# A change to a kernel

A Trainium2 kernel in raw Bass. Each change is traced through the code before it is run; then its result is given, and at the end why.

## The inputs

From the reference program:

~~~python
kernel_name = 'mk_perceiver_d4_seqx_r8_05fcd3'
~~~

The reference program's inputs, by name, type and shape:

~~~text
x: float32 [16, 64, 128]
ctx_1024: float32 [16, 1601, 128]
mask_BxS2_bk1: bool [16, 1601]
L0_xattn_Wq: float32 [128, 512]
L0_xattn_Wkv: float32 [128, 1024]
L0_xattn_Wo: float32 [512, 128]
L0_xattn_ln_x_g: float32 [128]
L0_xattn_ln_x_b: float32 [128]
L0_xattn_ln_l_g: float32 [128]
L0_xattn_ln_l_b: float32 [128]
L0_xattn_ln_o_g: float32 [128]
L0_xattn_ln_o_b: float32 [128]
L0_attn_Wq: float32 [64, 128]
L0_attn_Wk: float32 [64, 128]
L0_attn_Wv: float32 [128, 128]
L0_attn_Wog: float32 [128, 128]
L0_attn_Wi: float32 [8, 128]
L0_attn_bi: float32 [8]
L0_attn_Wf: float32 [8, 128]
L0_attn_bf: float32 [8]
L0_attn_ln_w: float32 [128]
L0_attn_ln_b: float32 [128]
L0_attn_Wout: float32 [128, 128]
L0_ffn_Wg: float32 [128, 8]
L0_ffn_W1: float32 [8, 128, 256]
L0_ffn_b1: float32 [8, 256]
L0_ffn_W2: float32 [8, 256, 128]
L0_ffn_b2: float32 [8, 128]
L1_xattn_W_q: float32 [128, 1024]
L1_xattn_W_k: float32 [128, 1024]
L1_xattn_W_v: float32 [128, 1024]
L1_xattn_W_o: float32 [1024, 128]
L1_xattn_b_o: float32 [128]
L1_attn_Wq: float32 [128, 128]
L1_attn_Wk: float32 [128, 128]
L1_attn_fc1_w: float32 [16, 1]
L1_attn_fc1_b: float32 [16]
L1_attn_fc2_w: float32 [128, 16]
L1_attn_fc2_b: float32 [128]
L1_ffn_w12: float32 [8, 512, 128]
L1_ffn_w3: float32 [8, 128, 256]
L1_ffn_gate_w: float32 [8, 128]
L2_xattn_Wq: float32 [128, 128]
L2_xattn_bq: float32 [128]
L2_xattn_Wk: float32 [128, 128]
L2_xattn_bk: float32 [128]
L2_xattn_Wv: float32 [128, 128]
L2_xattn_bv: float32 [128]
L2_attn_ln1_g: float32 [128]
L2_attn_ln1_b: float32 [128]
L2_attn_qkv_w: float32 [384, 128]
L2_attn_proj_w: float32 [128, 128]
L2_attn_proj_b: float32 [128]
L2_attn_pre_w: float32 [16, 16]
L2_attn_pre_b: float32 [16]
L2_attn_post_w: float32 [16, 16]
L2_attn_post_b: float32 [16]
L2_attn_ln2_g: float32 [128]
L2_attn_ln2_b: float32 [128]
L2_attn_fc1_w: float32 [512, 128]
L2_attn_fc1_b: float32 [512]
L2_attn_lnh_g: float32 [512]
L2_attn_lnh_b: float32 [512]
L2_attn_fc2_w: float32 [128, 512]
L2_attn_fc2_b: float32 [128]
L2_attn_gamma1: float32 [128]
L2_attn_gamma2: float32 [128]
L2_ffn_Wg: float32 [128, 8]
L2_ffn_bg: float32 [8]
L2_ffn_W1: float32 [8, 128, 512]
L2_ffn_b1: float32 [8, 512]
L2_ffn_W2: float32 [8, 512, 128]
L2_ffn_b2: float32 [8, 128]
L3_xattn_gamma_x: float32 [128]
L3_xattn_beta_x: float32 [128]
L3_xattn_gamma_l: float32 [128]
L3_xattn_beta_l: float32 [128]
L3_xattn_Wq: float32 [128, 512]
L3_xattn_Wkv: float32 [128, 1024]
L3_xattn_Wo: float32 [512, 128]
L3_attn_Wq_down: float32 [128, 1024]
L3_attn_Wk_down: float32 [128, 1024]
L3_attn_Wv_down: float32 [128, 1024]
L3_attn_Wq_up_c: float32 [64, 4]
L3_attn_Wq_up_e: float32 [64, 4]
L3_attn_Wk_up_c: float32 [64, 4]
L3_attn_Wk_up_e: float32 [64, 4]
L3_attn_Wv_up: float32 [64, 8]
L3_attn_Wc: float32 [128, 128]
L3_ffn_wf: float32 [128, 128]
L3_ffn_uf: float32 [128, 128]
L3_ffn_bf: float32 [128]
L3_ffn_wi: float32 [128, 128]
L3_ffn_ui: float32 [128, 128]
L3_ffn_bi: float32 [128]
L3_ffn_wc: float32 [128, 128]
L3_ffn_uc: float32 [128, 128]
L3_ffn_bc: float32 [128]
L3_ffn_wo: float32 [128, 128]
L3_ffn_uo: float32 [128, 128]
L3_ffn_bo: float32 [128]
L3_ffn_in_c: float32 [128]
~~~

## The kernel

This version passes the check below. Parts that the changes do not touch are left out, as marked.

~~~python
from contextlib import ExitStack
import numpy as np
import concourse.bass as bass
from concourse import mybir
ALU = mybir.AluOpType
ACT = mybir.ActivationFunctionType
AX = mybir.AxisListType.X
F32 = mybir.dt.float32
F32R = mybir.dt.float32r
BF16 = mybir.dt.bfloat16
U8 = mybir.dt.uint8
P = 128
# ... lines 13 to 16 left out
TOKENS = BATCHES * SEQ
# ... lines 18 to 53 left out
def over_tiles(ap, tiles):
    return ap.unsqueeze(1).to_broadcast([ap.shape[0], tiles, ap.shape[1]])
# ... lines 56 to 140 left out
def column_attention_stage(core, name, w, heads, scale, normed=False, first_loads=None):
    nc, lat = core.nc, core.lat
# ... lines 143 to 145 left out
    HALF = 8
# ... lines 147 to 157 left out
    WIDE = D + 1
# ... lines 159 to 193 left out
    with ExitStack() as ctx, ExitStack() as before_batches, ExitStack() as before_sums:
# ... lines 195 to 234 left out
        turned_bank, spare = s.ps("turned_bank", [P, BANK]), s.ps("spare", [P, BANK])
        first_banks = {("context", 0): spare[:], ("context", 3): turned_bank[:], ("queries", 0): acc[:, 0], ("queries", 1): acc[:, 1],
# ... lines 237 to 347 left out
        def _(pe):
            lane = Lane([spare], spare_full, spare_free)
# ... lines 350 to 365 left out
            def fill():
                if lane.count():
                    pe.wait_ge(spare_free, lane.count())
                return spare
# ... lines 370 to 466 left out
            def unit(u):
                for n, step in enumerate(STEPS):
# ... lines 469 to 492 left out
                    if job is None:
# ... lines 494 to 529 left out
                unit(u)
            pe.wait_ge(spare_free, lane.count())
# ... lines 532 to 537 stand in the diff
            if normed:
                normalize_act(nc, act, core.eps(EPS_5), TILES, stats, var_ready, std_ready, 1)
# ... lines 540 to 582 left out
            def take():
                act.wait_ge(spare_full, lane.count() + 1)
                lane.next()
                return spare
# ... lines 587 to 623 left out
            def unit(u):
                for n, step in enumerate(STEPS):
# ... lines 626 to 644 left out
                    if job is None:
# ... lines 646 to 707 left out
        def _(dve):
            lane, splits = Lane([spare], spare_full, spare_free), Lane([spare], spare_full, spare_free)
            if normed:
                normalize_twice_dve(nc, dve, y[:], lat[:], square[:], stats, var_ready, std_ready, 1)
            else:
                normalize_halves_dve(nc, dve, y[:], lat[:], square[:], stats, var_ready, std_ready, 0, y_ready)
# ... lines 714 to 730 left out
            def split_context(b, c):
                hi_rounded()
                emptied(split_chunk(b, c, spare))
            def split_queries(pair, q):
                hi_rounded()
                emptied(split_asked(pair, q, spare[:]))
# ... lines 737 to 770 left out
            def keep_sums(u):
                dve.wait_ge(sums_done, u + 1)
                sums = acc[:, :, 0:2 * WIDE].rearrange("p a (j d) -> p a j d", d=WIDE)
                nc.vector.reciprocal(rinv[:], sums[:, :, :, D])
                dve.drain()
                for a in range(2):
                    kept = nc.vector.tensor_tensor(mixed[:, 2 * a:2 * a + 2, :], sums[:, a, :, 0:D], over_last(rinv[:, a, :], D), ALU.mult)
# ... lines 778 to 802 left out
            def finish(job):
                if job[0] == "mixed":
                    dve.wait_ge(spare_full, lane.count() + 1)
                    of_g, of = job[1], job[2]
                    emptied(nc.vector.tensor_copy(mixedT[:, of // 2 % 2, HALF * of_g:HALF * (of_g + 1), of % 2, :],
                                                  spare[:].rearrange("p (h i) -> p h i", i=SEQ)))
# ... lines 809 to 827 left out
            def unit(u, job):
                for n, step in enumerate(STEPS):
# ... lines 830 to 833 left out
                    for k in step:
                        if u < UNITS:
                            see_tile(u, k)
                        if k == step.start and job is not None:
# ... lines 838 to 877 left out
            if normed:
# ... lines 879 to 886 left out
                nc.vector.tensor_tensor(lat[:], lat[:], y[:], ALU.add)
            else:
                nc.vector.tensor_tensor(lat[:], lat[:], turned, ALU.add)
def rotary_attention_stage(core, name, w, heads, scale):
    nc, lat = core.nc, core.lat
# ... lines 892 to 898 left out
    WIDE, OWN = KEYS + 2, SEQ + 2
# ... lines 900 to 906 left out
    HALF = KT // 2
# ... lines 908 to 911 left out
    BETWEEN = {0: {1: "queries"}, 1: {1: 0, 2: 1}, 2: {1: 2, 2: 3}, 3: {2: "output"}}
    PARTS = [[(q[0], len(q), P)] if q[-1] < CT - 1 else [(CT - 1, 1, TAIL), (CT, 1, OWN)] for q in QUADS]
    with ExitStack() as ctx, ExitStack() as before_batches:
# ... lines 915 to 942 left out
        score = s.ps("score", [P, 4 * BANK])
        bank_a = s.ps("bank_a", [P, BANK])
        bank_p = [s.ps(f"bank_p{i}", [P, BANK]) for i in range(2)]
        sums = s.ps("sums", [P, BANK])
# ... lines 947 to 957 left out
        first_banks = (bank_a, sums, score[:, 2 * BANK:3 * BANK], score[:, 3 * BANK:4 * BANK])
# ... lines 959 to 966 left out
        def lanes():
            return {"A": Lane([bank_a], a_full, a_free), "P": Lane(bank_p, projected_full, crossed_ready)}
# ... lines 969 to 1022 left out
        def _(pe):
# ... lines 1024 to 1059 left out
                filled("P", nc.tensor.matmul(bank, wk_hi[:, t, :], lo, start=False, stop=True))
            def scores(pair, parity, t, first=False):
# ... lines 1062 to 1066 left out
                for c, (c0, n) in enumerate(CHUNKS):
                    pe.wait_ge(keys_turned, NC * tile + c + 1)
                    mm = nc.tensor.matmul(score[:, c0:c0 + n], queries[:, pair % 2, parity, t * P:(t + 1) * P],
# ... lines 1070 to 1080 left out
            def sum_context(pair, parity, group, tiles, turned):
# ... lines 1082 to 1088 left out
                for k in tiles:
                    n = tile_of_keys[k][1]
                    mm = nc.tensor.matmul(sums[:, 0:GCOLS], rows[0:n, parity, k, :], probT[0:n, group, k, :],
# ... lines 1092 to 1101 left out
            def batch(pair, parity, first=False, last=False):
                before, after = preceding(pair, parity, 0)[0:2], following(pair, parity, R - 1)[0:2]
                turned = lane["A"].count()
                for t in range(R):
# ... lines 1106 to 1109 left out
                    for j in range(len(QUADS)):
                        sums, between = not (first and back), BETWEEN[t].get(j)
# ... lines 1112 to 1120 left out
                        if sums:
# ... lines 1122 to 1128 left out
                        elif between is not None and not last:
                            turn_context(*after, between)
                        if sums and behind:
# ... lines 1132 to 1146 left out
            def first_context(c):
# ... lines 1148 to 1152 left out
                for k in range(c0 // P, -(-(c0 + n) // P)):
                    size = tile_of_keys[k][1]
# ... lines 1155 to 1163 stand in the diff
                project(0, 0, 0, c)
            pe.wait_ge(w_loaded, LOADS)
# ... lines 1166 to 1185 left out
            pe.wait_ge(a_free, lane["A"].count())
            pe.wait_ge(exp_done, BATCHES * R)
# ... lines 1188 to 1193 stand in the diff
            normalize_act(nc, act, core.eps(EPS_5), TILES, stats, var_ready, std_ready, 1)
            normalize_act(nc, act, core.eps(EPS_5), TILES, stats, var_ready, std_ready, 2)
# ... lines 1196 to 1226 left out
            def exps(pair, parity, t):
                which = slice(t % 2, t % 2 + 1)
                act.wait_ge(peak_ready, tile_number(pair, parity, t) + 1)
                nc.scalar.activation(prob[:, t % 2, 0:KEYS], score[:, 0:KEYS], ACT.Exp, bias=neg_peak[:, which], scale=scale,
# ... lines 1231 to 1241 left out
            def keep_sums(pair, parity, group):
                act.wait_ge(sums_done, (pair * 2 + parity) * GROUPS + group + 1)
                nc.scalar.copy(mixed[:, group * 4:(group + 1) * 4, parity, :], sums[:, 0:GCOLS].rearrange("p (h i) -> p h i", i=SEQ))\
# ... lines 1245 to 1247 left out
            def batch(pair, parity, first=False, last=False):
                before, after = preceding(pair, parity, 0)[0:2], following(pair, parity, R - 1)[0:2]
                for t in range(R):
# ... lines 1251 to 1255 left out
                    for j in range(len(QUADS)):
# ... lines 1257 to 1273 left out
                        elif between is not None and not last:
# ... lines 1275 to 1297 left out
            keep_turned_act(nc, act, yT, (score[:, 0:BANK], score[:, BANK:2 * BANK]), y_turned, 1, yT_kept)
# ... lines 1299 to 1385 left out
        def _(dve):
# ... lines 1387 to 1400 left out
            def maximum(pair, parity, t):
                tile, which = tile_number(pair, parity, t), t % 2
                for h, (c0, n) in enumerate(HALVES):
                    dve.wait_ge(score_half, 2 * tile + h + 1)
                    nc.vector.tensor_reduce(peak[:, h:h + 1], score[:, c0:c0 + n], AX, ALU.max)
# ... lines 1406 to 1420 left out
            normalize_twice_dve(nc, dve, y[:], lat[:], square[:], stats, var_ready, std_ready, 1)
# ... lines 1422 to 1447 left out
            nc.vector.tensor_tensor(lat[:], lat[:], score[:, 0:TOKENS].rearrange("p (t d) -> p t d", d=D), ALU.add)
def single_head_stage(core, name, w, opening):
    nc, lat = core.nc, core.lat
# ... lines 1451 to 1458 left out
    with ExitStack() as ctx:
# ... lines 1460 to 1473 left out
        score = s.ps("score", [P, 4 * BANK])
        lane_bank = [s.ps(f"lane{i}", [P, BANK]) for i in range(3)]
        sums = s.ps("sums", [P, BANK])
# ... lines 1477 to 1489 left out
        first_banks = (score[:, 2 * BANK:3 * BANK], score[:, 3 * BANK:4 * BANK], sums[:])
        def lanes():
            return {"A": Lane(lane_bank[0:2], act_full, act_free), "D": Lane(lane_bank[2:3], dve_full, dve_free)}
# ... lines 1493 to 1511 left out
        def _(pe):
            lane = lanes()
            pe.wait_ge(w_loaded, opening.W_LOADS)
            for n, source in enumerate((wq, wk)):
                turn = nc.tensor.transpose(score[:, n * P:(n + 1) * P], source[:], core.ident[:])
# ... lines 1517 to 1531 left out
            turn_tiles_pe(nc, pe, core.ident[:], y[:], lane_bank[0:2], y_ready, 1, y_turned, by_halves=True)
            pe.wait_ge(w_kept, 1)
            nc.tensor.matmul(score[:, BANK:BANK + D], wT[:, 0, :], wT[:, 1, :], start=True, stop=True)
            nc.tensor.matmul(score[:, BANK + D:BANK + D + 1], wT[:, 1, :], bq[:], start=True, stop=True)\
# ... lines 1536 to 1563 left out
            def scores(pair, first=False):
                if not first:
                    pe.wait_ge(exp_done, pair)
                for c, (c0, n) in enumerate(CHUNKS):
                    for h in range(2):
                        mm = nc.tensor.matmul(score[h * SEQ:(h + 1) * SEQ, c0:c0 + n], queries[:, h * SEQ:(h + 1) * SEQ],
# ... lines 1570 to 1580 left out
            def sum_context(pair, parity, tiles, turned, first=False):
# ... lines 1582 to 1586 left out
                for k in tiles:
                    n = tile_of_keys[k][1]
                    for h in range(2):
                        mm = nc.tensor.matmul(sums[h * SEQ:(h + 1) * SEQ, 0:D], probT[0:n, k, h * SEQ:(h + 1) * SEQ],
# ... lines 1591 to 1618 left out
            turn_tiles_pe(nc, pe, core.ident[:], mixed[:], lane_bank[0:2], sums_kept, PAIRS, mixed_turned)
            pe.wait_ge(exp_done, PAIRS)
            pe.wait_ge(mixedT_kept, 2)
# ... lines 1622 to 1627 stand in the diff
            def keep_first(n):
                h, c = ALL_CTX[n]
# ... lines 1630 to 1637 left out
            nc.scalar.copy(wT[:].rearrange("p n d -> p (n d)"), score[:, 0:2 * P]).then_inc(w_kept, 1)
            for n in range(len(ALL_CTX) - 2, len(ALL_CTX)):
                keep_first(n)
            keep_turned_act(nc, act, yT, lane_bank[0:2], y_turned, 1, yT_kept)
            act.wait_ge(w_turned, 2)
            nc.scalar.copy(fold_qk[:], score[:, BANK:BANK + D])
            nc.scalar.copy(query_bias[:], score[:, BANK + D:BANK + D + 1]).then_inc(w_kept, 1)
# ... lines 1645 to 1657 left out
            def exps(pair):
                act.wait_ge(peak_ready, pair + 1)
                nc.scalar.activation(prob[:], score[:, 0:CTX], ACT.Exp, bias=neg_peak[:], scale=SCALE, accum_out=rsum[:])\
                    .then_inc(exp_done, 1)
            def keep_sums(pair):
                act.wait_ge(sums_done, pair + 1)
                nc.scalar.copy(mixed[:, bass.ds(pair, 1), :].rearrange("p a d -> p (a d)"), sums[:, 0:D]).then_inc(sums_kept, 1)
# ... lines 1665 to 1689 left out
            keep_turned_act(nc, act, mixedT, lane_bank[0:2], mixed_turned, 1, mixedT_kept)
# ... lines 1691 to 1715 left out
        def _(dve):
            lane = lanes()
            normalize_halves_dve(nc, dve, y[:], lat[:], square[:], stats, var_ready, std_ready, 0, y_ready)
# ... lines 1719 to 1729 left out
            def maximum(pair):
                for h, (c0, n) in enumerate(HALVES):
                    dve.wait_ge(score_half, 2 * pair + h + 1)
                    nc.vector.tensor_reduce(peak[:, h:h + 1], score[:, c0:c0 + n], AX, ALU.max)
# ... lines 1734 to 1762 left out
            nc.vector.tensor_tensor(lat[:], lat[:], over_tiles(bv_rows[:], TILES), ALU.add)
            dve.drain()
            dve.wait_ge(out_done, 1)
            nc.vector.tensor_tensor(lat[:], lat[:], score[:, 0:TOKENS].rearrange("p (t d) -> p t d", d=D), ALU.add)
def top2_mask_dve(nc, dve, prob, rank, low, mask, work):
# ... lines 1768 to 1770 left out
    for source, chosen in ((prob, first), (rest, mask)):
# ... lines 1772 to 1781 left out
        if chosen is first:
# ... lines 1783 to 1786 left out
def moe_stage(core, name, kind, wg, w1, b1, w2, b2, bg=None, load_next=None):
    nc, lat = core.nc, core.lat
    E = 8
    swiglu = kind == "swiglu"
    H = w2.shape[2] if swiglu else w1.shape[2]
    C = H // P
    WIDE = (2 if swiglu else 1) * H
    with ExitStack() as ctx:
# ... lines 1795 to 1811 left out
        if swiglu:
# ... lines 1813 to 1816 left out
        else:
# ... lines 1818 to 1821 left out
            if bg is not None:
                bg_sb = s.sb("bg", [P, E])
        hid = [s.ps(f"hid{i}", [P, TOKENS]) for i in range(2)]
        mix = s.ps("mix", [P, TILES, D])
        aux = [s.ps(f"aux{i}", [P, BANK]) for i in range(2)]
# ... lines 1827 to 1841 left out
        def _(sp):
            if swiglu:
# ... lines 1844 to 1850 left out
            else:
# ... lines 1852 to 1854 left out
                if bg is not None:
# ... lines 1856 to 1863 left out
                if load_next is not None:
                    load_next(sp)
# ... lines 1866 to 1871 stand in the diff
                turn = nc.tensor.transpose(aux[t // 4][:, (t % 4) * D:(t % 4 + 1) * D], y[:, t, :], core.ident[:])
# ... lines 1873 to 1875 left out
            def turn_weights(e):
# ... lines 1877 to 1882 left out
                for c in range(WIDE // P):
                    turn = nc.tensor.transpose(aux[0][:, c * P:(c + 1) * P], w1_rows[:, e, c, :], core.ident[:])
                turn.then_inc(w_turned, 1)
                pe.wait_ge(w2_loaded[min(e, 1)], 16)
                for c in range(C):
                    turn = nc.tensor.transpose(aux[1][:, c * P:(c + 1) * P], w2_rows[:, e, c * P:(c + 1) * P], core.ident[:])
                turn.then_inc(w_turned, 1)
# ... lines 1890 to 1895 stand in the diff
                                         start=True, stop=True)
            score.then_inc(logits_done, 1)
            if swiglu:
# ... lines 1899 to 1906 left out
            def expert_hidden(e):
                pe.wait_ge(w_split, e + 1)
                for c in range(C):
                    j = e * C + c
                    if swiglu:
                        for half in range(2):
                            if j:
                                pe.wait_ge(h_ready, 2 * (j - 1) + half + 1)
                            hidden_half(hid[0], e, c * P, half)
                            hidden_half(hid[1], e, H + c * P, half)
                    else:
                        if j >= 2:
                            pe.wait_ge(h_ready, j - 1)
                        for half in range(2):
                            hidden_half(hid[j % 2], e, c * P, half)
            def expert_out(e):
                if swiglu:
# ... lines 1924 to 1933 left out
                for t in range(TILES):
                    for c in range(C):
# ... lines 1936 to 1941 stand in the diff
            for e in range(E):
                if e == 1 and not swiglu:
                    pe.wait_ge(gate_ready, 1)
                    for t in range(TILES):
                        turn = nc.tensor.transpose(aux[t // 4][0:E, (t % 4) * P:(t % 4 + 1) * P], gate[:, t, :],
# ... lines 1947 to 1950 left out
                if swiglu and e + 2 < E:
                    turn_weights(e + 2)
                expert_out(e)
            if not swiglu:
                pe.wait_ge(gateT_ready, 1)
                pe.wait_ge(mix_used, E)
# ... lines 1957 to 1962 stand in the diff
                for e in range(E):
# ... lines 1964 to 1969 left out
        def _(act):
            normalize_halves_act(nc, act, core.eps(EPS_5), TILES, square, stats, var_ready, std_ready, 0)
            def keep_weights(e):
                act.wait_ge(w_turned, 2 * e + 1)
                nc.scalar.copy(w1_hi[:, e, :], aux[0][:, 0:WIDE]).then_inc(w_rounded, 1)
                act.wait_ge(w_turned, 2 * e + 2)
                nc.scalar.copy(w2_sb[:, e].rearrange("p c d -> p (c d)"), aux[1][:, 0:C * P]).then_inc(w2_kept, 1)
            act.wait_ge(y_turned, 1)
            nc.scalar.copy(yT_hi[:, 0:BANK], aux[0][:]).then_inc(yT_rounded, 1)
            act.wait_ge(yT_ready, 1)
            nc.scalar.copy(yT_hi[:, BANK:2 * BANK], aux[1][:]).then_inc(yT_rounded, 1)
            if swiglu:
                act.wait_ge(wg_turned, 1)
                nc.scalar.copy(wg_sb[:], hid[0][:, 0:E]).then_inc(wg_kept, 1)
# ... lines 1984 to 1986 left out
            def hidden_of(e):
                for c in range(C):
                    j = e * C + c
                    if swiglu:
                        for half in range(2):
# ... lines 1992 to 1994 left out
                            nc.scalar.activation(silu[:, half, :], hid[0][:, half * BANK:(half + 1) * BANK], ACT.Silu)\
                                .then_inc(silu_done, 1)
                    else:
# ... lines 1998 to 2000 left out
                        nc.scalar.activation(hT[:, e % 2, c, :], hid[j % 2][:],
                                             ACT.Relu if kind == "relu" else ACT.Gelu,
                                             bias=b1_sb[:, e, c:c + 1]).then_inc(h_ready, 1)
            if not swiglu:
                act.wait_ge(bias_loaded, 16 * E)
            for e in range(E):
                hidden_of(e)
                if swiglu and e + 1 < E:
                    keep_weights(e + 1)
                if e == 1 and not swiglu:
                    act.wait_ge(gate_turned, 1)
                    for half in range(2):
                        last = nc.scalar.copy(gateT[:, half * BANK:(half + 1) * BANK], aux[half][0:E, :])
                    last.then_inc(gateT_ready, 1)
        @block.vector
        def _(dve):
            normalize_halves_dve(nc, dve, y[:], lat[:], square[:], stats, var_ready, std_ready, 0, y_ready)
            dve.wait_ge(y_turned, 2)
            nc.vector.tensor_copy(yT[:, BANK:2 * BANK], aux[1][:]).then_inc(yT_ready, 1)
            dve.wait_ge(yT_rounded, 1)
            nc.vector.tensor_copy(yT[:, 0:BANK], aux[0][:]).then_inc(yT_ready, 1)
            for half in range(2):
                part = slice(half * BANK, (half + 1) * BANK)
                dve.wait_ge(yT_rounded, half + 1)
                nc.vector.tensor_tensor(yT_lo[:, part], aux[half][:], yT_hi[:, part], ALU.subtract).then_inc(yT_split, 1)
            scores = logits.rearrange("p (t e) -> p t e", e=E)
            peak, total = norm[:, 0, :], norm[:, 1, :]
            def split_weights(e):
                dve.wait_ge(w_rounded, e + 1)
                nc.vector.tensor_tensor(w1_lo[:, e, :], aux[0][:, 0:WIDE], w1_hi[:, e, :], ALU.subtract).then_inc(w_split, 1)
            def take_logits():
                dve.wait_ge(logits_done, 1)
                if bg is not None:
# ... lines 2034 to 2040 left out
            def mask_and_sum():
                dve.wait_ge(exp_done, 1)
                if swiglu:
# ... lines 2044 to 2049 left out
                nc.vector.tensor_tensor(gate[:] if swiglu else prob[:], prob[:], over_last(total, E), ALU.mult)
# ... lines 2051 to 2066 left out
            def gate_products(e, c):
                j = e * C + c
                for half in range(2):
# ... lines 2070 to 2074 left out
                    nc.vector.tensor_tensor(hT[:, e % 2, c, part], hid[1][:, part], silu[:, half, :], ALU.mult).then_inc(h_ready, 1)
# ... lines 2076 to 2088 left out
            if swiglu:
# ... lines 2090 to 2100 left out
            for e in range(E):
                if swiglu and e + 1 < E:
# ... lines 2103 to 2106 left out
                mix_in(e)
            if not swiglu:
# ... lines 2109 to 2114 stand in the diff
        if by_halves and t == 4:
            pe.wait_ge(ready, ready_at + 1)
# ... lines 2117 to 2119 left out
def keep_turned_act(nc, act, out, banks, turned, turned_at, kept, scale=None, bias=None):
    for half in range(len(banks)):
        act.wait_ge(turned, turned_at + half)
        dst = out[:, half * BANK:(half + 1) * BANK]
        if scale is None:
# ... lines 2125 to 2129 left out
def mlstm_stage(core, name, w):
    nc, lat = core.nc, core.lat
    NH, DQK, DV, CAP = 8, 8, 16, 15.0
    PAIRS, HALF, WITH_SUM = TILES, P // 2, DV + 1
    QD = NH * DQK
    AT_K, AT_V, AT_I, WIDE = QD, 2 * QD, 2 * QD + NH * DV, 2 * QD + NH * DV + 2 * NH
    with ExitStack() as ctx:
# ... lines 2137 to 2163 left out
        bank = [s.ps(f"bank{i}", [P, BANK]) for i in range(8)]
# ... lines 2165 to 2184 left out
        def _(sp):
# ... lines 2186 to 2192 left out
                sp.dma_start(dst[:], w[src]).then_inc(out_w_loaded, 16)
            sp.dma_start(gain[:], w["ln_w"].partition_broadcast(P)).then_inc(late_loaded, 16)
# ... lines 2195 to 2200 stand in the diff
            for rows in (wq_rows, wk_rows, wv_rows, wi_rows, wf_rows):
                n = rows.shape[0]
# ... lines 2203 to 2220 left out
            pe.wait_ge(out_w_loaded, 16 * 2)
# ... lines 2222 to 2227 stand in the diff
            turn.then_inc(gates_turned, 1)
            pe.wait_ge(out_w_kept, 1)
            for t in range(TILES):
# ... lines 2231 to 2236 stand in the diff
                                           core.ident[0:HALF, 0:HALF])
# ... lines 2238 to 2256 left out
            def sums(p):
# ... lines 2258 to 2267 left out
            for p in range(PAIRS):
                shifts(p)
                scores(p)
                if p >= 2:
# ... lines 2272 to 2283 stand in the diff
            keep_turned_act(nc, act, yT, bank[0:2], y_turned, 1, yT_kept)
# ... lines 2285 to 2317 left out
            def keep_sums(p):
                act.wait_ge(num_done, p + 1)
                for h in range(2):
                    for b in range(2):
                        sums = num_bank[p % 2][h * HALF:(h + 1) * HALF, 0:2 * NH * WITH_SUM]
                        kept = nc.scalar.copy(num[b * HALF:(b + 1) * HALF, p, :, h, :],
                                              sums.rearrange("r (j b h v) -> r j b h v", b=2, h=2, v=WITH_SUM)[:, :, b, h, :])
# ... lines 2325 to 2349 left out
        def _(dve):
            normalize_halves_dve(nc, dve, y[:], lat[:], square[:], stats, var_ready, std_ready, 0, y_ready)
# ... lines 2352 to 2429 left out
            for half in range(2):
                part = lat[:, 4 * half:4 * half + 4, :]
                nc.vector.tensor_tensor(part, part, bank[4 + half][:].rearrange("p (t d) -> p t d", d=D), ALU.add)
def causal_exp_stage(core, name, w):
    nc, lat = core.nc, core.lat
    INNER = 16
    with ExitStack() as ctx:
# ... lines 2437 to 2457 left out
        bank = [s.ps(f"bank{i}", [P, BANK]) for i in range(6)]
# ... lines 2459 to 2470 left out
        def _(sp):
            for dst, src in ((rows[:, 0, :], w["Wq"]), (rows[:, 1, :], w["Wk"]), (fc2_rows[:], w["fc2_w"]),
# ... lines 2473 to 2475 left out
                             (fc2_b[:], w["fc2_b"].partition_broadcast(P))):
# ... lines 2477 to 2482 stand in the diff
            nc.tensor.transpose(bank[3][0:INNER, 0:D], fc2_rows[:], core.ident[:]).then_inc(w_turned, 1)
# ... lines 2484 to 2486 left out
            for t in range(TILES):
                mm = nc.tensor.matmul(bank[2 + t // 2][:, (t % 2) * 2 * D:(t % 2 + 1) * 2 * D], yT[:, t * P:(t + 1) * P],
# ... lines 2489 to 2515 stand in the diff
            act.wait_ge(w_turned, 1)
# ... lines 2517 to 2535 left out
        def _(dve):
            normalize_halves_dve(nc, dve, y[:], lat[:], square[:], stats, var_ready, std_ready, 0, y_ready)
# ... lines 2538 to 2561 left out
            nc.vector.tensor_tensor(lat[:], lat[:], over_tiles(fc2_b[:], TILES), ALU.add)
            dve.drain()
            for h in range(2):
                part = lat[:, 4 * h:4 * h + 4, :]
                nc.vector.tensor_tensor(part, part, bank[4 + h][:].rearrange("p (t d) -> p t d", d=D), ALU.add)
def projected_mlp_stage(core, name, w):
    nc, lat = core.nc, core.lat
    HID = 512
    C = HID // P
    with ExitStack() as ctx:
# ... lines 2572 to 2581 left out
        hid = s.sb("hid", [P, TILES, HID])
        hidT = s.sb("hidT", [P, 2, C, P])
        bank = [s.ps(f"bank{i}", [P, BANK]) for i in range(8)]
# ... lines 2585 to 2608 left out
        def _(pe):
# ... lines 2610 to 2614 left out
            nc.tensor.transpose(bank[4][:, 0:D], ahead.proj_rows[:], core.ident[:]).then_inc(w_turned, 1)
            pe.wait_ge(ahead.down_loaded, ahead.DOWN_LOADS)
# ... lines 2617 to 2622 stand in the diff
                        else ahead.gate_rows[:, 4 * j + i, :]
                    turn = nc.tensor.transpose(bank[5 + n % 3][:, i * P:(i + 1) * P], rows, core.ident[:])
# ... lines 2625 to 2642 left out
            for t in range(TILES):
                if t == 3:
                    pe.wait_ge(heads_kept, 1)
                if t >= 4:
# ... lines 2647 to 2652 stand in the diff
                    if t >= 2:
                        pe.wait_ge(hidT_act, t - 1)
                        pe.wait_ge(hidT_dve, t - 1)
                    for c in range(C):
                        turn = nc.tensor.transpose(half_bank(t, c), hid[:, t, c * P:(c + 1) * P],
                                                   core.ident[:])
                    turn.then_inc(hid_turned, 1)
                if t >= 1:
                    u = t - 1
                    pe.wait_ge(hidT_act, t)
                    pe.wait_ge(hidT_dve, t)
                    for c in range(C):
# ... lines 2665 to 2670 stand in the diff
                kind, j = LATER[n]
                act.wait_ge(later_turned, n + 1)
# ... lines 2673 to 2691 left out
            for t in range(TILES):
                act.wait_ge(hid_biased, t + 1)
                nc.scalar.activation(hid[:, t, :], hid[:, t, :], ACT.Gelu).then_inc(gelu_done, 1)
# ... lines 2695 to 2702 left out
        def _(dve):
            first = square[:, :, 0:D]
            normalize_halves_dve(nc, dve, x[:], lat[:], first, stats, var_ready, std_ready, 0, x_ready)
# ... lines 2706 to 2730 left out
            def measure(t):
                dve.wait_ge(gelu_done, t + 1)
                nc.vector.bn_stats(moments[:, t, :], hid[:, t, :])
            for t in range(TILES):
                dve.wait_ge(hid_done, t + 1)
                nc.vector.tensor_tensor(hid[:, t, :], bank[4 + t % 4][:], fc1_b[:], ALU.add).then_inc(hid_biased, 1)
                if t >= 2:
                    measure(t - 2)
            nc.vector.tensor_tensor(lat[:], lat[:], x[:], ALU.add)
# ... lines 2740 to 2749 left out
            def normalise(t):
                nc.vector.tensor_scalar(hid[:, t, :], hid[:, t, :], mean_var[:, t, 0:1], rstd[:, t:t + 1],
# ... lines 2752 to 2762 left out
            nc.vector.tensor_tensor(lat[:], lat[:], over_tiles(row["fc2_b"][:], TILES), ALU.add)
# ... lines 2764 to 2768 left out
            nc.vector.tensor_tensor(lat[:], lat[:], z[:], ALU.add)
def latent_attention_stage(core, name, w):
    nc, lat = core.nc, core.lat
    NH, DH, DHE = 16, 8, 4
    UP = 3 * DHE
    DV = DH + 1
    with ExitStack() as ctx:
# ... lines 2776 to 2795 left out
        score = [s.ps(f"score{i}", [P, NH * SEQ]) for i in range(2)]
        bank = [s.ps(f"bank{i}", [P, BANK]) for i in range(4)]
# ... lines 2798 to 2804 left out
        prob_turned, probT_kept, mixed_done, mixed_kept = (s.sem("prob_turned"), s.sem("probT_kept"), s.sem("mixed_done"),
                                                           s.sem("mixed_kept"))
# ... lines 2807 to 2810 left out
        def _(sp):
# ... lines 2812 to 2814 left out
            sp.dma_start(own_head[:], core.w["c_own_head"]).then_inc(loaded, 16)
# ... lines 2816 to 2821 stand in the diff
                if t >= 2:
# ... lines 2823 to 2826 left out
            for b in range(BATCHES):
                if b % 4 == 0 and b >= 8:
                    pe.wait_ge(v_kept, b // 4 - 1)
                mm = nc.tensor.matmul(bank[(b // 4) % 2][:, (b % 4) * D:(b % 4 + 1) * D],
                                      y_twice[:, b].rearrange("p n j -> p (n j)"), headsV[:].rearrange("p h d -> p (h d)"),
# ... lines 2832 to 2837 stand in the diff
                    t = (j % 2) * 4 + i
                    turn = nc.tensor.transpose(score[j // 2][:, (j % 2) * BANK + i * P:(j % 2) * BANK + (i + 1) * P],
# ... lines 2840 to 2842 left out
            def scores(t):
# ... lines 2844 to 2849 left out
                for half in range(2):
                    for b in (2 * t, 2 * t + 1):
                        mm = nc.tensor.matmul(score[t % 2][(b % 2) * SEQ:(b % 2 + 1) * SEQ, half * BANK:(half + 1) * BANK],
                                              qT[:, b * SEQ:(b + 1) * SEQ],
                                              k_diag[:, b % 4].rearrange("p h j -> p (h j)")[:, half * BANK:(half + 1) * BANK],
                                              start=True, stop=True)
# ... lines 2856 to 2861 stand in the diff
                        pe.wait_ge(probT_kept, 2 * (t - 1) + half + 1)
                    for i in range(4):
                        pair = 4 * half + i
                        turn = nc.tensor.transpose(bank[half][:, i * P:(i + 1) * P],
                                                   prob[:, t % 2].rearrange("p h j -> p (h j)")[:, pair * P:(pair + 1) * P],
# ... lines 2867 to 2874 stand in the diff
                        mm = nc.tensor.matmul(bank[2 + t % 2][rows, pair * 2 * DV:(pair + 1) * 2 * DV],
# ... lines 2876 to 2880 left out
            for t in range(TILES):
                if t + 1 < TILES:
                    scores(t + 1)
# ... lines 2884 to 2894 stand in the diff
            keep_turned_act(nc, act, yT, bank[0:2], y_turned, 1, yT_kept)
# ... lines 2896 to 2902 left out
            for j in range(4):
                act.wait_ge(rot_turned, j + 1)
                nc.scalar.copy((kT if j < 2 else qT)[:, (j % 2) * BANK:(j % 2 + 1) * BANK],
                               score[j // 2][:, (j % 2) * BANK:(j % 2 + 1) * BANK]).then_inc(rotT_kept, 1)
# ... lines 2907 to 2924 left out
        def _(dve):
            normalize_halves_dve(nc, dve, y[:], lat[:], square[:], stats, var_ready, std_ready, 0, y_ready)
# ... lines 2927 to 2953 left out
            def shift(t):
                dve.wait_ge(score_done, 2 * t + 2)
                rows = prob[:, t % 2]
                nc.vector.tensor_tensor(rows, score[t % 2][:].rearrange("p (h j) -> p h j", j=SEQ),
# ... lines 2958 to 2962 left out
            def normalise(t):
                dve.wait_ge(mixed_done, t + 1)
                sums = bank[2 + t % 2][:, 0:NH * DV].rearrange("p (h d) -> p h d", d=DV)
                nc.vector.reciprocal(rsum[:, t % 2, :], sums[:, :, DH])
                dve.drain()
                nc.vector.tensor_tensor(mixed[:, t, :].rearrange("p (h d) -> p h d", d=DH), sums[:, :, 0:DH],
                                        over_last(rsum[:, t % 2, :], DH), ALU.mult).then_inc(mixed_kept, 1)
# ... lines 2970 to 2977 left out
            for half in range(2):
                part = lat[:, 4 * half:4 * half + 4, :]
                nc.vector.tensor_tensor(part, part, bank[2 + half][:].rearrange("p (t d) -> p t d", d=D), ALU.add)
def gated_recurrence_stage(core, name, w):
    nc, lat = core.nc, core.lat
    STEPS = BATCHES
    F, I, G = 0, 1, 2
    with ExitStack() as ctx:
# ... lines 2986 to 2991 left out
        gates = s.sb("gates", [P, 3, SEQ])
# ... lines 2993 to 2999 stand in the diff
        y_ready, y_turned, yT_kept = s.sem("y_ready"), s.sem("y_turned"), s.sem("yT_kept")
# ... lines 3001 to 3005 left out
        def _(sp):
            with nc.allow_non_contiguous_dma("bias columns"):
                for n, src in enumerate(("bf", "bi", "bc", "bo", "in_c")):
# ... lines 3009 to 3015 stand in the diff
                    before = step - len(banks_of[gate])
# ... lines 3017 to 3020 left out
            token_part(0)
# ... lines 3022 to 3027 stand in the diff
                        .then_inc(pre_done, 1)
# ... lines 3029 to 3043 left out
        def _(act):
# ... lines 3045 to 3047 left out
            for step in range(STEPS):
                for gate, func in ((F, ACT.Sigmoid), (I, ACT.Sigmoid), (G, ACT.Tanh)):
                    act.wait_ge(pre_done, 3 * step + gate + 1)
                    if step >= 1 and gate == F:
# ... lines 3052 to 3059 left out
        def _(dve):
            normalize_halves_dve(nc, dve, y[:], lat[:], square[:], stats, var_ready, std_ready, 0, y_ready)
# ... lines 3062 to 3064 left out
            for step in range(STEPS):
                dve.wait_ge(gates_done, 3 * step + 1)
                nc.vector.tensor_tensor(kept[:], state[:], gates[:, F, :], ALU.mult)
                dve.wait_ge(gates_done, 3 * step + 3)
                nc.vector.tensor_tensor(added[:], gates[:, I, :], gates[:, G, :], ALU.mult)
# ... lines 3070 to 3072 left out
            for half in range(2):
                dve.wait_ge(out_turned, half + 1)
                part = lat[:, 4 * half:4 * half + 4, :]
# ... lines 3076 to 3108 left out
        self.core, self.w = core, w
# ... lines 3110 to 3134 left out
        self.core, self.w = core, w
# ... lines 3136 to 3146 left out
class Core:
    def __init__(self, nc, lat, ident, small):
        self.nc, self.lat, self.ident, self.small = nc, lat, ident, small
# ... lines 3150 to 3184 left out
STAGES = {
# ... lines 3186 to 3192 left out
    "L1_ffn": lambda core, w: moe_stage(core, "L1_ffn", "swiglu", w["L1_ffn_gate_w"], w["L1_ffn_w12"], None,
# ... lines 3194 to 3202 left out
def build(nc, w, out, stages=tuple(STAGES)):
    with ExitStack() as ctx:
        Stage.resting = Resting()
        s = Stage(nc, ctx, "all")
        lat = s.sb("lat", [P, TILES, D])
        ident = s.sb("ident", [P, P])
        small = s.sb("small", [P, 16])
        loaded, stored = s.sem("loaded"), s.sem("stored")
        core = Core(nc, lat, ident, small)
        core.w = w
        core.ctx_hat = nc.dram_tensor("context_normalised", (BATCHES, CTX, D), F32, kind="Internal").ap()
        with nc.Block() as block:
            @block.sync
            def _(sp):
                sp.dma_start(lat[:], w["x"].rearrange("(t b) i d -> (b i) t d", b=2)).then_inc(loaded, 16)
# ... lines 3218 to 3236 left out
        with nc.Block() as block:
            @block.sync
            def _(sp):
                sp.dma_start(out.rearrange("(t b) i d -> (b i) t d", b=2), lat[:]).then_inc(stored, 16)
# ... lines 3241 to 3254 left out
~~~

## The check

Each version is built for the chip and then run in the instruction-level simulator with its race detector on. The run must end, and the outputs must be finite and agree with the reference within bounds. A version can fail by a data race, a semaphore race, a deadlock, NaN or inf, wrong values, a read of memory that it has not written, or a refusal by the build. The simulator fills memory that was never written with NaN and refuses most reads of bytes that still belong to an earlier tile.

## Change 1, to the kernel above

~~~diff
--- before.py
+++ after.py
@@ -532,6 +532,7 @@
             for t in range(TILES):
                 turn = nc.tensor.transpose(ring[:, t * P:(t + 1) * P], outT[:, t * P:(t + 1) * P], core.ident[:])
             turn.then_inc(out_turned, 1)
+            keep_clock_pe(nc, core, spare[:, 0:2 * P], 14 if normed else 3, over_tiles(core.ident[:], 2))
         @block.scalar
         def _(act):
             lane = Lane([spare], spare_full, spare_free)
@@ -1155,9 +1156,11 @@
                     turn = nc.tensor.transpose(first_banks[c][:, k * P - c0:k * P - c0 + size], gained[0:size, 0, k, :],
                                                core.ident[0:size, 0:size])
                 turn.then_inc(first_full, 1)
+            keep_clock_pe(nc, core, bank_p[0][:, 0:2 * P], 18)
             pe.wait_ge(cleared, 2)
             for c in range(len(CTX_CHUNKS)):
                 first_context(c)
+            keep_clock_pe(nc, core, bank_p[0][:, 0:2 * P], 4)
             turn_tiles_pe(nc, pe, core.ident[:], y[:], (score[:, 0:BANK], score[:, BANK:2 * BANK]), y_ready, 1, y_turned)
             pe.wait_ge(wk_split, 1)
             for c in range(2):
@@ -1188,6 +1191,7 @@
             for t in range(TILES):
                 turn = nc.tensor.transpose(score[:, t * P:(t + 1) * P], outT[:, t * P:(t + 1) * P], core.ident[:])
             turn.then_inc(out_turned, 1)
+            keep_clock_pe(nc, core, sums[:, 0:2 * P], 3, over_tiles(core.ident[:], 2))
         @block.scalar
         def _(act):
             lane = lanes()
@@ -1622,6 +1626,7 @@
             for t in range(TILES):
                 mm = nc.tensor.matmul(score[:, t * P:(t + 1) * P], mixedT[:, t * P:(t + 1) * P], wv[:], start=True, stop=True)
             mm.then_inc(out_done, 1)
+            keep_clock_pe(nc, core, lane_bank[0][:, 0:2 * P], 3, over_tiles(core.ident[:], 2))
         @block.scalar
         def _(act):
             lane = lanes()
@@ -1866,6 +1871,7 @@
         gate_loads = 2 if bg is not None else 1
         @block.tensor
         def _(pe):
+            keep_clock_pe(nc, core, hid[0][:, 0:2 * P], 9)
             for t in range(TILES):
                 if t % 4 == 0:
                     pe.wait_ge(y_ready, t // 4 + 1)
@@ -1890,6 +1896,7 @@
             if swiglu:
                 nc.tensor.transpose(hid[0][:, 0:E], wg_rows[:], core.ident[0:E, 0:E]).then_inc(wg_turned, 1)
                 pe.wait_ge(wg_kept, 1)
+            keep_clock_pe(nc, core, hid[1][:, 0:2 * P], 3)
             pe.wait_ge(yT_ready, 2)
             for t in range(TILES):
                 score = nc.tensor.matmul(logits[:, t * E:(t + 1) * E], yT[:, t * P:(t + 1) * P], wg_sb[:],
@@ -1936,6 +1943,8 @@
                         out = nc.tensor.matmul(mix[:, t, :], hT[:, e % 2, c, t * P:(t + 1) * P], w2_sb[:, e, c, :],
                                                start=(c == 0), stop=(c == C - 1))
                 out.then_inc(mix_done, 1)
+            if swiglu:
+                keep_clock_pe(nc, core, hid[1][:, 0:2 * P], 2)
             expert_hidden(0)
             if swiglu:
                 turn_weights(1)
@@ -1957,6 +1966,7 @@
                 for t in range(TILES):
                     out = nc.tensor.matmul(mix[:, t, :], gateT[:, t * P:(t + 1) * P], b2_sb[:], start=True, stop=True)
                 out.then_inc(mix_done, 1)
+            keep_clock_pe(nc, core, aux[0][:, 0:2 * P], 3, over_tiles(core.ident[:], 2))
         if not swiglu:
             @block.gpsimd
             def _(pool):
@@ -2109,6 +2119,9 @@
                 mix_in(E)
                 dve.drain()
             nc.vector.tensor_tensor(lat[:], lat[:], acc[:], ALU.add)
+def keep_clock_pe(nc, core, out, times, moving=None):
+    for _ in range(times):
+        nc.tensor.matmul(out, core.ident[:], core.lat[:, 0:2, :] if moving is None else moving, start=True, stop=True)
 def turn_tiles_pe(nc, pe, ident, source, banks, ready, ready_at, turned, by_halves=False):
     pe.wait_ge(ready, ready_at)
     for t in range(source.shape[1]):
@@ -2195,6 +2208,7 @@
             sp.dma_start(shift[:], w["ln_b"].partition_broadcast(P)).then_inc(late_loaded, 16)
         @block.tensor
         def _(pe):
+            keep_clock_pe(nc, core, bank[7][:, 0:2 * P], 9)
             turn_tiles_pe(nc, pe, core.ident[:], y[:], bank[0:2], y_ready, 1, y_turned, by_halves=True)
             pe.wait_ge(w_loaded, 16 * 5)
             at = 0
@@ -2222,6 +2236,7 @@
             for n, rows in enumerate((wog_rows, wout_rows)):
                 turn = nc.tensor.transpose(bank[3][:, n * D:(n + 1) * D], rows[:], core.ident[:])
             turn.then_inc(out_w_turned, 1)
+            keep_clock_pe(nc, core, bank[7][:, 0:2 * P], 5)
             pe.wait_ge(gates_ready, 1)
             for g in range(2):
                 turn = nc.tensor.transpose(bank[7][0:HALF, g * P:(g + 1) * P], gates[:, g, :], core.ident[:])
@@ -2231,6 +2246,7 @@
                 mm = nc.tensor.matmul(bank[2 + t // 4][:, (t % 4) * D:(t % 4 + 1) * D], yT[:, t * P:(t + 1) * P], wogT[:],
                                       start=True, stop=True)
             mm.then_inc(og_done, 1)
+            keep_clock_pe(nc, core, bank[4][:, 0:2 * P], 2)
             pe.wait_ge(scanned, 1)
             for n in range(2):
                 turn = nc.tensor.transpose(bank[7][:, 2 * P + n * HALF:2 * P + (n + 1) * HALF], scans[:, 2 * n, :],
@@ -2272,12 +2288,14 @@
                     sums(p - 2)
             sums(PAIRS - 2)
             sums(PAIRS - 1)
+            keep_clock_pe(nc, core, bank[5][:, 0:2 * P], 26)
             turn_tiles_pe(nc, pe, core.ident[:], h_tok[:], bank[2:4], h_gated, 1, h_turned)
             pe.wait_ge(hT_kept, 2)
             for t in range(TILES):
                 mm = nc.tensor.matmul(bank[4 + t // 4][:, (t % 4) * D:(t % 4 + 1) * D], hT[:, t * P:(t + 1) * P], woutT[:],
                                       start=True, stop=True)
             mm.then_inc(out_done, 1)
+            keep_clock_pe(nc, core, bank[7][:, 0:2 * P], 3, over_tiles(core.ident[:], 2))
         @block.scalar
         def _(act):
             normalize_halves_act(nc, act, core.eps(EPS_5), TILES, square, stats, var_ready, std_ready, 0)
@@ -2477,6 +2495,7 @@
                 sp.dma_start(dst, src).then_inc(loaded, 16)
         @block.tensor
         def _(pe):
+            keep_clock_pe(nc, core, bank[5][:, 0:2 * P], 9)
             pe.wait_ge(loaded, 16 * LOADS)
             for n in range(2):
                 nc.tensor.transpose(bank[2][:, n * D:(n + 1) * D], rows[:, n, :], core.ident[:])
@@ -2489,27 +2508,32 @@
                                       wT[:], start=True, stop=True)
                 if t % 2:
                     mm.then_inc(qk_done, 1)
+            keep_clock_pe(nc, core, bank[0][:, 0:2 * P], 9)
             pe.wait_ge(qk_turned_by_pos, 1)
             for n in range(2 * TILES):
                 turn = nc.tensor.transpose(bank16[n // 8][:, (n % 8) * P:(n % 8 + 1) * P], qk[:, n, :], ident16[:])
                 if n % 8 == 7:
                     turn.then_inc(qk_turned, 1)
+            keep_clock_pe(nc, core, bank[4][:, 0:2 * P], 3)
             pe.wait_ge(qkT_kept, 2)
             for b in range(BATCHES):
                 t, rows_of = b // 2, slice((b % 2) * SEQ, (b % 2 + 1) * SEQ)
                 mm = nc.tensor.matmul(bank[0][rows_of, t * SEQ:(t + 1) * SEQ], qkT[:, 2 * t, rows_of],
                                       qkT[:, 2 * t + 1, rows_of], start=True, stop=True)
             mm.then_inc(scores_done, 1)
+            keep_clock_pe(nc, core, bank[4][:, 0:2 * P], 8)
             pe.wait_ge(hidden_ready, 1)
             for t in range(TILES):
                 turn = nc.tensor.transpose(bank[2 + t // 4][0:INNER, (t % 4) * P:(t % 4 + 1) * P], hidden[:, t, :],
                                            core.ident[:])
             turn.then_inc(hidden_turned, 1)
+            keep_clock_pe(nc, core, bank[0][:, 0:2 * P], 2)
             pe.wait_ge(hiddenT_kept, 2)
             for t in range(TILES):
                 mm = nc.tensor.matmul(bank[4 + t // 4][:, (t % 4) * D:(t % 4 + 1) * D], hiddenT[:, t * P:(t + 1) * P],
                                       fc2T[:], start=True, stop=True)
             mm.then_inc(out_done, 1)
+            keep_clock_pe(nc, core, bank[0][:, 0:2 * P], 3, over_tiles(core.ident[:], 2))
         @block.scalar
         def _(act):
             normalize_halves_act(nc, act, core.eps(EPS_5), TILES, square, stats, var_ready, std_ready, 0)
@@ -2617,6 +2641,7 @@
             pe.wait_ge(ahead.gate_loaded, ahead.GATE_LOADS)
             for n, (kind, j) in enumerate(LATER):
                 if n >= 3:
+                    keep_clock_pe(nc, core, bank[1][:, 0:2 * P], 2)
                     pe.wait_ge(later_kept, n - 2)
                 for i in range(4):
                     rows = ahead.down[:, j // 2, ((j % 2) * 4 + i) * P:((j % 2) * 4 + i + 1) * P] if kind == "down" \
@@ -2647,6 +2672,7 @@
                     pe.wait_ge(hid_biased, t - 3)
                 nc.tensor.matmul(bank[4 + t % 4][:], zT[:, t * P:(t + 1) * P], fc1T[:], start=True, stop=True)\
                     .then_inc(hid_done, 1)
+            keep_clock_pe(nc, core, bank[0][:, 0:2 * P], 14)
             for t in range(TILES + 1):
                 if t < TILES:
                     pe.wait_ge(hid_ready, t + 1)
@@ -2665,6 +2691,7 @@
                         mm = nc.tensor.matmul(bank[2 + u // 4][:, (u % 4) * D:(u % 4 + 1) * D], hidT[:, u % 2, c, :],
                                               fc2T[:, c, :], start=(c == 0), stop=(c == C - 1))
             mm.then_inc(out_done, 1)
+            keep_clock_pe(nc, core, bank[0][:, 0:2 * P], 5, over_tiles(core.ident[:], 2))
         @block.scalar
         def _(act):
             def keep_later(n):
@@ -2816,6 +2843,7 @@
             sp.dma_start(parity[:], core.w["c_parity"]).then_inc(loaded, 16)
         @block.tensor
         def _(pe):
+            keep_clock_pe(nc, core, bank[3][:, 0:2 * P], 9)
             turn_tiles_pe(nc, pe, core.ident[:], y[:], bank[0:2], y_ready, 1, y_turned, by_halves=True)
             pe.wait_ge(yT_kept, 2)
             for t in range(TILES):
@@ -2832,6 +2860,7 @@
                                       start=True, stop=True)
                 if b % 4 == 3:
                     mm.then_inc(v_done, 1)
+            keep_clock_pe(nc, core, score[1][:, 0:2 * P], 8)
             pe.wait_ge(rot_ready, 2)
             for j in range(4):
                 for i in range(4):
@@ -2856,6 +2885,9 @@
                         if half == 1:
                             mm.then_inc(score_done, 1)
             def mix(t):
+                if t >= 2:
+                    pe.wait_ge(mixed_kept, t - 1)
+                keep_clock_pe(nc, core, bank[2 + t % 2][:, 2 * P:4 * P], 1 if t else 6)
                 pe.wait_ge(exp_done, t + 1)
                 for half in range(2):
                     if t >= 1:
@@ -2867,8 +2899,6 @@
                                                    core.ident[:])
                     turn.then_inc(prob_turned, 1)
                 pe.wait_ge(probT_kept, 2 * t + 2)
-                if t >= 2:
-                    pe.wait_ge(mixed_kept, t - 1)
                 for pair in range(NH // 2):
                     for b in (2 * t, 2 * t + 1):
                         rows = slice((b % 2) * SEQ, (b % 2 + 1) * SEQ)
@@ -2884,11 +2914,13 @@
                 mix(t)
             pe.wait_ge(loaded, 16 * LOADS)
             turn_tiles_pe(nc, pe, core.ident[:], mixed[:], bank[0:2], mixed_kept, TILES, mixed_turned)
+            keep_clock_pe(nc, core, score[0][:, 0:2 * P], 3)
             pe.wait_ge(mixedT_kept, 2)
             for t in range(TILES):
                 mm = nc.tensor.matmul(bank[2 + t // 4][:, (t % 4) * D:(t % 4 + 1) * D], mixedT[:, t * P:(t + 1) * P], wc[:],
                                       start=True, stop=True)
             mm.then_inc(out_done, 1)
+            keep_clock_pe(nc, core, score[0][:, 0:2 * P], 4, over_tiles(core.ident[:], 2))
         @block.scalar
         def _(act):
             normalize_halves_act(nc, act, core.eps(EPS_5), TILES, square, stats, var_ready, std_ready, 0)
@@ -2993,7 +3025,7 @@
         kept, added = s.sb("kept", [P, SEQ]), s.sb("added", [P, SEQ])
         outT = s.sb("outT", [P, TOKENS])
         bank = [s.ps(f"bank{i}", [P, BANK]) for i in range(8)]
-        banks_of = {F: (bank[4], bank[7], bank[0]), I: (bank[5], bank[2], bank[1]), G: (bank[6], bank[3])}
+        banks_of = {F: (bank[4], bank[7], bank[0]), I: (bank[5], bank[2]), G: (bank[6], bank[3])}
         def gate_part(gate, step):
             return banks_of[gate][step % len(banks_of[gate])][:, 0:SEQ]
         loaded, var_ready, std_ready = s.sem("loaded"), s.sem("var_ready"), s.sem("std_ready")
@@ -3009,7 +3041,9 @@
                     sp.dma_start(bias[:, n:n + 1], column(w[src])).then_inc(loaded, 16)
         @block.tensor
         def _(pe):
+            keep_clock_pe(nc, core, bank[7][:, 0:2 * P], 9)
             turn_tiles_pe(nc, pe, core.ident[:], y[:], bank[0:2], y_ready, 1, y_turned, by_halves=True)
+            keep_clock_pe(nc, core, bank[7][:, 0:2 * P], 3)
             pe.wait_ge(yT_kept, 2)
             def token_part(step):
                 for gate in (F, I, G):
@@ -3022,6 +3056,7 @@
             for step in range(STEPS):
                 if step + 1 < STEPS:
                     token_part(step + 1)
+                    keep_clock_pe(nc, core, bank[1][:, 0:2 * P], 1)
                 pe.wait_ge(state_ready, step + 1)
                 for gate in (F, I, G):
                     nc.tensor.matmul(gate_part(gate, step), wT[:, 4 + gate, :], state[:], start=False, stop=True)\
~~~

### Trace

1. Hunks in order.
- Column stage end: 14 or 3 matmuls into `spare`, moving `ident`.
- Rotary: 18 and 4 matmuls into `bank_p[0]`, moving `lat`; 3 into `sums`, moving `ident`.
- Single head end: 3 into `lane_bank[0]`, `ident`.
- MoE: 9 into `hid[0]`, 3 and 2 into `hid[1]` (all `lat`), 3 into `aux[0]` (`ident`).
- New helper `keep_clock_pe`: no wait, no increment.
- mLSTM: 9 and 5 into `bank[7]`, 2 into `bank[4]`, 26 into `bank[5]` (`lat`), 3 into `bank[7]` (`ident`).
- Causal exp: `bank[5]`, `bank[0]`, `bank[4]`, `bank[4]`, `bank[0]` (`lat`), last `bank[0]` (`ident`).
- Projected MLP: 2 per late trip into `bank[1]`, 14 into `bank[0]` (`lat`), 5 into `bank[0]` (`ident`).
- Latent attention: `bank[3]`, `score[1]`, upper half of `bank[2 + t % 2]`, `score[0]` (`lat`), `score[0]` (`ident`); the wait on `mixed_kept` moves earlier.
- Recurrence: `bank[7]` twice, `bank[1]` per step (`lat`); `bank[1]` leaves `banks_of[I]`.

2. Operand legality. Output is `[P, 256]` fp32, 1024 bytes, inside a 2 KiB bank. Stationary is `ident` `[128, 128]`; moving is `core.lat[:, 0:2, :]`, 2 x 128 = 256 columns (the stages place `D` and `P` blocks interchangeably), or `ident` broadcast over 2. Both operands are SBUF and fp32. `start=True, stop=True` overwrites, so stale PSUM contents do not enter. These shapes are legal.

3. Who writes `lat`? `build` loads it before the stages. Each stage then updates it on the vector engine. At a stage's start the earlier writes lie in earlier blocks. Inside a stage a helper reading `lat` must be ordered before that stage's first update of `lat`. The default moving operand therefore makes each mid-stage call a new read of a buffer that the vector engine will write.

4. End calls with `ident`. After `out_turned` or `out_done` the vector engine writes `lat`, and the helper then reads only `ident`. In the single-head stage it writes `lane_bank[0]` after `pe.wait_ge(mixedT_kept, 2)`, when the scalar copies out of `lane_bank[0:2]` have finished; the vector engine is reading `score`. In the column stage `pe.wait_ge(spare_free, lane.count())` precedes, and no later lane use is printed. These close.

5. MoE. Is the last `aux[0]` write clear of readers? For the non-swiglu kinds `pe.wait_ge(gateT_ready, 1)` follows the scalar copies of both `aux` banks. For swiglu, `turn_weights(7)` is read by scalar and by `split_weights(7)`; `expert_hidden(7)` waits `w_split >= 8`, and that subtraction itself waited for `w_rounded`. Does a `lat` read meet a write? The printed residual update is `lat[:] + acc[:]` after `mix_in`, which waits on later matmuls; it follows the `hid[1]` fillers. Closed on the printed lines.

6. Latent attention, wait moved. For t = 2, `mixed_kept >= 1` is normalise(0), which needs `mixed_done >= 1`, issued in `mix(0)`. For t = 7, it needs 6, normalise(5), whose matmuls were issued in `mix(5)`. `scores(t + 1)` is issued before `mix(t)`, so a vector shift of t + 1 is not starved either. Filler columns 256 to 511 avoid `NH * DV` = 144 columns, and the moved wait keeps the bank free of the vector reader. The exact vector loop order is left out, but no cycle shows.

7. Recurrence. `I` has two banks now; `before = step - len(banks_of[gate])` follows the new length. For step 0 it uses `bank[5]`, step 1 `bank[2]`, step 2 `bank[5]` again. `bank[1]` was read by `keep_turned_act`, and `pe.wait_ge(yT_kept, 2)` precedes the step loop. The bank is private to the filler there. Closed.

8. Causal exp. `lat` is first updated by `lat[:] + over_tiles(fc2_b[:], TILES)`, and the final additions from `bank[4 + h]` follow with no printed wait between. A wait on `out_done` must thus lie in the lines left out ahead of them; whether it stands before the bias addition's neighbours is consistent with that. It would put the bias after the `lat` fillers, which precede `out_done`. No fault is shown.

9. Projected MLP, 14 fillers. Tensor order: for t = 0 to 7, `pe.wait_ge(hid_biased, t - 3)` for t >= 4, then matmul `.then_inc(hid_done, 1)`; then 14 matmuls reading `core.lat[:, 0:2, :]`; then `pe.wait_ge(hid_ready, t + 1)`. Vector order: for t = 0 to 7, `dve.wait_ge(hid_done, t + 1)`, bias addition into `hid`, `measure(t - 2)` for t >= 2; then `nc.vector.tensor_tensor(lat[:], lat[:], x[:], ALU.add)`.

10. Does anything order those 14 reads before that write? At t = 0, `hid_done >= 1` releases vector; at t = 4 the tensor engine needs `hid_biased >= 1`; at t = 7, `hid_biased >= 4`. The last vector trip needs `hid_done >= 8`, signalled by the matmul just ahead of the fillers. It then runs one bias addition, and `measure(5)` after `gelu_done >= 6`. `gelu_done` comes from scalar, which waits on `hid_biased`, from vector. None of these depends on a filler finishing. The fillers carry no increment, and the next tensor signal, `hid_turned`, comes after a wait on `hid_ready`, later than the `lat` write or unrelated to it.

11. Could order in the other direction close it? The tensor engine's last wait before the fillers is `hid_biased >= 4`, while the `lat` addition follows the eighth `hid_biased`. So the write is not before the reads either. The Trainium skill's overview says the engines run in parallel unless a semaphore stands between them, and calls unsynchronised access to the same memory a hazard. The bytes overlap: vector writes all of `lat`, including tiles 0 and 1. Values stay right, since filler output in `bank[0]` is discarded, but the pair is unordered.

12. The `bank[1]` fillers in the late-weight loop run before the fc1 matmuls, hence before `hid_done`, so their reads of `lat` are ordered by `hid_done >= 8` against that write. Only the 14 stand exposed.

13. Forecast: the build should accept the operands and no deadlock shows. The fault expected first is the SBUF race between the 14 filler reads of `lat` and the vector engine's `lat + x`, unordered on every schedule. Wrong values are unlikely because the filler results are unused.

Verdict before the run: it fails with a data race (chance of passing: 7 in 100).

### Result

The version failed with a data race.

~~~text
RaceCondition: Single-core race (core 0)
WRITE(all_lat) without proper synchronization with prior op READ(all_lat) which is PE instruction #7697, but this WRITE is only synchronized with PE instructions through #7686.
Prior Instruction I-19482 :  PE Matmult out=[dt.float32@L2_attn_bank0_set:[[512, 128], [1, 256]]] in=[dt.float32@all_lat_set:[[1024, 128], [1, 256]], dt.float32@all_ident_set:[[128, 128], [1, 128]]] start_tensor_calc=True stop_tensor_calc=True tile_size=(128, 128) tile_position=(0, 0) 
Current Instruction I-19822 : DVE TensorTensor out=[dt.float32@all_lat_set:[[1024, 128], [1, 1024]]] in=[dt.float32@all_lat_set:[[1024, 128], [1, 1024]], dt.float32@L2_attn_x_set:[[1024, 128], [1, 1024]]] op=AluOpType.add 
~~~

## Trying a fix

Steps 9 to 11 found it: PE #7697, likely one of the 14 fillers, reads `all_lat` and writes `L2_attn_bank0`; DVE I-19822, adding `L2_attn_x`, is synchronized only through PE #7686. Moving `ident` removes the unordered read without adding a wait; no other printed filler shows this slip.

~~~diff
--- before.py
+++ after.py
@@ -2673,5 +2673,5 @@
                 nc.tensor.matmul(bank[4 + t % 4][:], zT[:, t * P:(t + 1) * P], fc1T[:], start=True, stop=True)\
                     .then_inc(hid_done, 1)
-            keep_clock_pe(nc, core, bank[0][:, 0:2 * P], 14)
+            keep_clock_pe(nc, core, bank[0][:, 0:2 * P], 14, over_tiles(core.ident[:], 2))
             for t in range(TILES + 1):
                 if t < TILES:
~~~

The 14 matmuls no longer touch `lat`, so `lat + x` has no unordered filler read to meet. Shape, count, bank and semaphores stay as they were, and the same broadcast of `ident` already feeds the five closing fillers of this stage. The remaining risk is a later stage whose vector engine updates `lat` in lines left out while fillers still read it; the printed updates stand behind final results, so a pass is likely. Chance of passing: 86 in 100.

The patched version passed the check.

The run confirms that removing the `lat` read from the 14 fillers ends the race, and that no second fault stood behind it; the patched version was not run on a chip. The patch removes the race without added order, and gives up `lat` as those fillers' data. The forecast's "the printed updates stand behind final results" goes too far: this stage's own `lat + x` stands ahead of its final results, and the single-head stage adds `bv_rows` to `lat` before `dve.wait_ge(out_done, 1)`.

## Why change 1 failed

The deciding rule is in the message: a write needs synchronisation with earlier reads of the same bytes by another engine. The Trainium skill's architecture overview agrees that engines are parallel unless a semaphore stands between them. Before the change no printed tensor-engine line of this stage read `lat`, so the addition had no such reader to wait for.

On a chip the fillers' read cannot alter the DVE sum, and no printed line uses their product before overwriting it, so only the checker objects (not run).

The trace in hindsight. The forecast was right, and steps 9 to 11 decided it. The pair in the message matches step 13. Step 5 (`mix_in`), step 8 (`out_done`), step 6 (the vector loop order) and step 7 (the recurrence's own copy of `bank[1]`) rested on left-out lines. Step 4 closed its group with explicit waits for only the column and single-head stages. The patched version changes only the 14-filler call and passes, so under the simulator those open places, and step 12's "Only the 14 stand exposed", hold. The trace named no second fault, and none appeared.

To carry over. When filler instructions without an increment are added after an engine's last signal, check every buffer they read, not only the bank they write, against every write that another engine can make to it before that engine is ordered behind the fillers, for example by a later signal of theirs.
